# A change to a kernel

A Trainium2 kernel in raw Bass. Each change is traced through the code before it is run; then its result is given, and at the end why.

## The kernel

This version passes the check below. Parts that the changes do not touch are left out, as marked.

~~~python
from contextlib import ExitStack
import concourse.bass as bass
from concourse import mybir
P = 128
ALU = mybir.AluOpType
ACT = mybir.ActivationFunctionType
AX_X = mybir.AxisListType.X
F32 = mybir.dt.float32
F32R = mybir.dt.float32r
I16 = mybir.dt.int16
I32 = mybir.dt.int32
U8 = mybir.dt.uint8
# ... lines 13 to 22 stand in the diff
GANG = 4
# ... lines 24 to 31 stand in the diff
TRIPLE = 3
WIN = 32
FAR_WIN = 112
NODE_P = 125
# ... lines 36 to 39 left out
def gnn_kernel(nc, x, src, dst, edge_attr, edge_w, edge_b, root_w, root_b, gamma, beta, pred_w, pred_b, out):
    N, D = x.shape
    E, F = edge_attr.shape
    L = edge_w.shape[0]
    FD = F * D
    GE = P * TILES
    G = E // GE
    BODIES = G // SLOTS
    PER = N // NODE_P
    CHUNKS = PER // SUB
    CN = NODE_P * SUB
    NB = G * BLOCKS
    R = -(-NB // GANG)
# ... lines 53 to 65 stand in the diff
    with ExitStack() as ctx:
        def sb(name, shape, dt=F32):
            return ctx.enter_context(nc.sbuf_tensor(name, shape, dt))
        def ps(name, shape):
# ... lines 70 to 79 stand in the diff
        xw = [xbig[:, i * TILES * WIDTH:(i + 1) * TILES * WIDTH].rearrange("p (a b) -> p a b", b=WIDTH)
              for i in range(TRIPLE)]
        x_far = xbig[:, 0:RUN * WIDTH].rearrange("p (a b) -> p a b", b=WIDTH)
# ... lines 83 to 98 stand in the diff
        dst_rel = sb("dst_rel", [P, NB, RUN], I16)
        base_i = sb("base_i", [P, R], I32)
        base_f = sb("base_f", [P, R * GANG])
# ... lines 102 to 118 stand in the diff
        low_d = xbig[0:G, low_at + R * GANG:low_at + R * GANG + NB]
        apart_f = xbig[:, low_at + 2 * R * GANG:low_at + 3 * R * GANG]
        agg = sb("agg", [D, N + FAR_WIN])
        x_nm = xbig[0:NODE_P, 0:PER * D].rearrange("p (m d) -> p m d", d=D)
# ... lines 123 to 139 left out
        low_id_i = sb("low_id_i", [P, FOLD], I32)
        col = sb("col", [P, P])
        row = sb("row", [P, 1])
        ident = sb("ident", [P, P])
# ... lines 144 to 172 left out
        bank = [ps(f"bank{i}", [P, 512]) for i in range(8)]
# ... lines 174 to 180 left out
        p_sel = [bank[3 + i][:, 0:SELW] for i in range(BANKS)]
        p_t = [bank[i][0:NODE_P, 0:SUB * D].rearrange("p (m d) -> p m d", d=D) for i in range(TURNS)]
        WIDE = TILES * F
        assert PAIR * WIDE + FAR_WIN <= 512
        p_ea = [bank[7][:, i * WIDE:(i + 1) * WIDE].rearrange("p (j f) -> p j f", f=F) for i in range(PAIR)]
        p_col = bank[7][:, PAIR * WIDE:PAIR * WIDE + FAR_WIN]
# ... lines 187 to 192 left out
        s_iota = sem("iota_done")
# ... lines 194 to 201 left out
        s_table = sem("table_written")
# ... lines 203 to 210 left out
        s_sum = sem("layer_summed")
        s_diag = sem("norm_on_diagonals")
        s_norm = sem("norm_spread")
# ... lines 214 to 227 stand in the diff
        s_low = sem("low_onehot_ready")
        s_pick = sem("tile_picked")
        s_taken = sem("pick_taken")
        s_mask = sem("masks_ready")
        s_xg = sem("picks_summed")
        s_xc = sem("rows_copied")
# ... lines 234 to 270 left out
        def rounds_done(g):
            return R if g == G - 1 else BLOCKS * (g + 1) // GANG
        def rounds_of(g):
            return range(rounds_done(g - 1) if g else 0, rounds_done(g))
# ... lines 275 to 281 stand in the diff
            eng.sem_inc(s_mark, 1)
        def farthest(eng):
            eng.wait_ge(s_flag, 1)
            return eng.value_load(far_i[0:1, 0:1], min_val=0, max_val=N + WIN)
        @block.sync
        def _(sp):
            sp.dma_start(x_nm, x.rearrange("(p m) d -> p m d", m=PER)).then_inc(s_x, 16)
            sp.dma_start(w_all[:], edge_w.rearrange("l f (i o) -> (f i) l o", o=D)).then_inc(s_const, 16)
            sp.dma_start(eb_all[:], edge_b.rearrange("l (i o) -> i l o", o=D)).then_inc(s_const, 16)
            sp.dma_start(rw_all[:], root_w.rearrange("l i o -> i l o")).then_inc(s_const, 16)
            sp.dma_start(rb_all[:], root_b).then_inc(s_const, 16)
            sp.dma_start(gam[:], gamma).then_inc(s_const, 16)
            sp.dma_start(bet[:], beta).then_inc(s_const, 16)
            sp.dma_start(pw[:], pred_w).then_inc(s_const, 16)
# ... lines 296 to 311 stand in the diff
                    sp.dma_start(far_idx, src_b[bass.ds(n, 1), :, :].rearrange("n p j -> (n p) j")).then_inc(s_fload, 16)
                    sp.dma_start(far_ea, ea_b[bass.ds(n, 1), :, :, :].rearrange("n p j f -> (n p) j f")
                                 ).then_inc(s_fload, 16)
# ... lines 315 to 331 stand in the diff
                    load_keys(layer, 0, u)
                for b in range(1, BODIES):
                    for u in range(SLOTS):
                        load_edges(layer, b, u)
                        load_keys(layer, b, u)
                far = farthest(sp)
                with sp.If(far > WIN - 1):
                    load_far(layer)
# ... lines 340 to 345 stand in the diff
            for u in range(AHEAD):
                load_keys(0, 0, u)
            for layer in range(L - 1):
# ... lines 349 to 355 left out
            sp.wait_ge(s_bn, L)
            sp.dma_start(x_nm, x.rearrange("(p m) d -> p m d", m=PER)).then_inc(s_x, 16)
            sp.wait_ge(s_rows, L + 1)
            sp.dma_start(out.rearrange("(p m) d -> p m d", m=PER), rows).then_inc(s_out, 16)
            sp.wait_ge(s_out, 16)
        @block.gpsimd
        def _(pool):
            pool.iota(col_i[:], [[1, P]], base=0, channel_multiplier=0).then_inc(s_iota, 1)
            pool.iota(row_i[:], [[0, 1]], base=0, channel_multiplier=1).then_inc(s_iota, 1)
            for k in range(FOLD):
                pool.iota(low_id_i[:, k:k + 1], [[0, 1]], base=k * P, channel_multiplier=1).then_inc(s_iota, 1)
            def gather_far(layer):
                with pool.Fori(0, NB) as n:
                    pool.wait_ge(s_fload, (layer * NB + n) * 32 + 32)
# ... lines 370 to 375 left out
            def gather(layer):
                pool.wait_ge(s_table, layer * 16 + 16)
                apart(pool)
                for b in range(BODIES):
                    for u in range(SLOTS):
# ... lines 381 to 387 stand in the diff
                                out=xg[u][:, j, :], out_offset=None, in_=table[:, :],
                                in_offset=bass.IndirectOffsetOnAxis(ap=idx[u][:, j:j + 1], axis=0),
                            ).then_inc(s_gath[u], 16)
                far = farthest(pool)
                with pool.If(far > WIN - 1):
                    gather_far(layer)
                pool.sem_inc(s_mark, 1)
# ... lines 395 to 397 left out
        def _(dve):
            steps = [0]
            def step(ins):
                steps[0] += 1
                ins.then_inc(s_v, 1)
                dve.wait_ge(s_v, steps[0])
# ... lines 404 to 419 stand in the diff
            nc.vector.memset(agg[:, N:N + FAR_WIN], 0.0)
            nc.vector.memset(base_f[:, NB:R * GANG], float(-(1 << 14)))
            step(nc.vector.tensor_copy(row[:], row_i[:]))
            nc.vector.tensor_copy(p_col, col[:, 0:FAR_WIN]).then_inc(s_col, 1)
            nc.vector.tensor_scalar(ident[:], col[:], row[:, 0:1], None, ALU.is_equal).then_inc(s_ident, 1)
# ... lines 425 to 429 left out
            squares = (spread[0:NODE_P, :, :, :].rearrange("p a b c -> p (a b c)")[:, 0:PER * D]
                       .rearrange("p (m d) -> p m d", d=D))
            step(nc.vector.tensor_tensor(squares, rows, rows, ALU.mult))
            nc.vector.tensor_reduce(ln_v[:], squares, AX_X, ALU.add).then_inc(s_var, 1)
            dve.wait_ge(s_std, 1)
# ... lines 435 to 450 stand in the diff
            step(nc.vector.memset(ones[:], 1.0))
            dve.sem_inc(s_base, 1)
            dve.wait_ge(s_baseT, 1)
            nc.vector.tensor_reduce(low_c[:, 0:GANG], bank[0][0:G, 0:GANG * P].rearrange("g (c p) -> g c p", p=P), AX_X,
                                    ALU.min)
            step(nc.vector.tensor_reduce(low_c[:, GANG:BLOCKS], bank[2][0:G, 0:P], AX_X, ALU.min))
            for c in range(BLOCKS):
                last = nc.vector.tensor_scalar(low_d[:, c * G:(c + 1) * G], ident[0:G, 0:G], low_c[:, c:c + 1], None,
                                               ALU.mult)
            last.then_inc(s_base, 1)
# ... lines 461 to 467 left out
            for c in range(GANG):
                q = slice(c * WIN, (c + 1) * WIN)
                last = nc.vector.tensor_scalar(slide[q, :], apart_4[q, :, c], row[q, 0:1], float(-c * WIN), ALU.add, ALU.add)
# ... lines 471 to 494 left out
            def segments_far(layer):
                with dve.Fori(0, NB) as n:
                    m0 = layer * NB + n
                    done = m0 * (2 + 3 * FAR)
# ... lines 499 to 506 left out
                    with dve.Fori(0, FAR) as w:
# ... lines 508 to 518 left out
                        here = agg[:, bass.ds(base, FAR_WIN)]
                        dve.wait_ge(s_fmm, m + 1)
                        nc.vector.tensor_tensor(here, here, p_far_agg, ALU.add).then_inc(s_fadd, 1)
                        dve.wait_ge(s_fadd, m + 1)
                        apart(dve)
            def onehots(buf, rel):
                _, tiles, wide = buf.shape
# ... lines 526 to 528 left out
            def products(buf, rows_of, features):
                tiles = buf.shape[1]
                xj = rows_of.unsqueeze(2).to_broadcast([P, tiles, F, D])
                ef = features.unsqueeze(3).to_broadcast([P, tiles, F, D])
                return nc.vector.tensor_tensor(
# ... lines 534 to 546 stand in the diff
                dve.wait_ge(s_seg, k + CREDIT - 1)
                n = (b * SLOTS + u) * BLOCKS
                onehots(hot[k % PAIR][:], dst_rel[:, n:n + BLOCKS, :].rearrange("p n j -> p (n j)")).then_inc(s_hot, 1)
# ... lines 550 to 584 stand in the diff
                for r in rounds_of(g):
                    n = layer * R + r
                    if n >= SHIFTS:
                        dve.wait_ge(s_T, n - SHIFTS + 1)
                    nc.vector.tensor_scalar(merge[r % SHIFTS][:], p_col[:, 0:SPAN], slide[:, r:r + 1], None,
                                            ALU.is_equal).then_inc(s_merge, 1)
            def add_quad(layer, q):
# ... lines 592 to 594 left out
                for r, base in zip(rounds, bases):
                    here = agg[:, bass.ds(base, SPAN)]
                    dve.wait_ge(s_add, layer * R + r + CREDIT)
                    nc.vector.tensor_tensor(here, here, p_agg[r % QROUNDS], ALU.add).then_inc(s_add, 1)
# ... lines 599 to 605 left out
            def segments(layer):
# ... lines 607 to 633 left out
                dve.sem_inc(s_mark, 1)
# ... lines 635 to 641 left out
            for layer in range(L - 1):
                segments(layer)
                taken = [0]
                def link(ins):
                    taken[0] += 1
# ... lines 647 to 653 stand in the diff
                dve.wait_ge(s_stats, layer * CHUNKS + CHUNKS)
                apart(dve)
# ... lines 656 to 661 left out
                dve.sem_inc(s_bn, 1)
                nc.vector.tensor_scalar(bn_diag[:, 0:D], ident[0:D, 0:D], bn_a[:], None, ALU.mult)
                nc.vector.tensor_scalar(bn_diag[:, D:2 * D], ident[0:D, 0:D], bn_b[:], None,
                                        ALU.mult).then_inc(s_diag, 1)
# ... lines 666 to 674 left out
                nc.vector.tensor_scalar(rows, rows, 0.0, None, ALU.max).then_inc(s_rows, 1)
# ... lines 676 to 679 left out
            dve.sem_inc(s_bn, 1)
            dve.wait_ge(s_x, 32)
            for c, u, n in node_chunks(dve, (2 * L - 1) * CHUNKS):
                dve.wait_ge(s_root, n + (1 + CREDIT))
                nc.vector.tensor_tensor(rows[:, bass.ds(c * SUB, SUB), :], p_t[u % TURNS],
                                        x_nm[:, bass.ds(c * SUB, SUB), :], ALU.add).then_inc(s_node, 1)
            dve.wait_ge(s_node, 2 * L * CHUNKS + CREDIT)
            nc.vector.tensor_tensor(rows, rows, pb[:].unsqueeze(1).to_broadcast([NODE_P, PER, D]),
# ... lines 688 to 697 stand in the diff
                          dst_b[NB // 2:NB, :, :].rearrange("n p j -> p n j")).then_inc(s_dst, 16)
# ... lines 699 to 706 stand in the diff
                for u in range(SLOTS):
                    c = cb * SLOTS + u
                    act.wait_ge(s_chT, cb * SLOTS + (u + 1))
                    nc.scalar.activation(chunk_of(c), p_r[u % TURNS], ACT.Copy).then_inc(s_first, 1)
# ... lines 711 to 723 left out
            def copy_transposed(layer, g):
                for r in rounds_of(g):
                    if r % QROUNDS == 0 and layer + r:
                        act.wait_ge(s_mm, layer * QUADS + r // QROUNDS)
                    act.wait_ge(s_T, layer * R + r + 1)
                    nc.scalar.activation(zT[:, r % QROUNDS, :], p_zT, ACT.Copy)
                    nc.scalar.activation(zxT[:, r % QROUNDS, :], p_zxT, ACT.Copy).then_inc(s_zT, 1)
            def copy_segments_far(layer):
                with act.Fori(0, NB) as n:
                    with act.Fori(0, FAR) as w:
                        m = (layer * NB + n) * FAR + w
                        act.wait_ge(s_fseg, m + 1)
                        nc.scalar.activation(far_z, p_far, ACT.Copy).then_inc(s_fz, 1)
                        act.wait_ge(s_fT, m + 1)
                        nc.scalar.activation(far_zT[:], p_farT, ACT.Copy)
                        nc.scalar.activation(far_zxT[:], p_farxT, ACT.Copy).then_inc(s_fzT, 1)
            def compare_keys(layer, b, u, half, between=None):
# ... lines 741 to 749 stand in the diff
                    nc.scalar.activation(distance[f][:, 0:tiles.stop - tiles.start, :], key[u % KEYS][:, tiles, :], ACT.Abs,
                                         bias=low_id[:, f:f + 1]).then_inc(s_dist, 1)
                if between is not None:
                    copy_rounds(layer, between)
                for f in range(FOLD):
                    act.wait_ge(s_dist, before + f + 2)
                    nc.scalar.activation(low_hot[:, f, tiles, :], distance[f][:, 0:tiles.stop - tiles.start, :], ACT.Relu,
                                                bias=one[:], scale=-1.0).then_inc(s_dist, 1)
                act.wait_ge(s_dist, before + 2 * FOLD + 1)
                act.sem_inc(s_low, 1)
            def copy_picked_rows(layer, b, u):
# ... lines 761 to 772 stand in the diff
                for b, first, last in bodies(act):
                    for u in range(SLOTS):
# ... lines 775 to 788 left out
                act.sem_inc(s_mark, 1)
            for layer in range(L - 1):
                copy_segments(layer)
                for c, u, n in node_chunks(act, (layer * 2 + 1) * CHUNKS):
                    act.wait_ge(s_root, n + (1 + CREDIT))
                    nc.scalar.activation(rows[:, bass.ds(c * SUB, SUB), :], p_t[u % TURNS], ACT.Copy).then_inc(s_node, 1)
# ... lines 795 to 798 left out
            copy_segments(L - 1)
            act.wait_ge(s_bn, L)
# ... lines 801 to 820 stand in the diff
                    last = nc.tensor.transpose(to, low_p[:, c * G:(c + 1) * G], ident[:])
                last.then_inc(s_baseT, 1)
                pe.wait_ge(s_base, 2)
                nc.tensor.matmul(bank[1][:, 0:GANG * G], ones[0:G, :], low_d[:, 0:GANG * G], start=True, stop=True)
# ... lines 825 to 827 left out
                nc.tensor.transpose(bank[0][0:1, 0:P], far_p[:], ident[:]).then_inc(s_baseT, 1)
            for cb in range(CHUNKS // SLOTS):
                if cb == CHUNKS // SLOTS - 2:
                    find_bases()
                for u in range(SLOTS):
# ... lines 833 to 835 left out
                    for m in range(SUB):
                        last = nc.tensor.transpose(p_r[u % TURNS][:, m, :], stage[u][:, m, :],
# ... lines 838 to 848 left out
            def sum_tiles(g, buf, onehots):
                for j in range(RUN):
                    for a in range(BLOCKS):
                        n, t = g * BLOCKS + a, a * RUN + j
                        c = n % GANG
                        done = nc.tensor.matmul(p_z[n // GANG % PAIR][c * WIN:(c + 1) * WIN, :], onehots[:, t, :],
                                                buf[:, t, :], start=j == 0, stop=j == RUN - 1)
                return done
            def segment_sums_far(layer):
                with pe.Fori(0, NB) as n:
                    pe.wait_ge(s_fprod, layer * NB + n + 1)
                    apart(pe)
                    with pe.Fori(0, FAR) as w:
                        m = (layer * NB + n) * FAR + w
                        pe.wait_ge(s_fhot, m + 1)
                        for j in range(RUN):
                            last = nc.tensor.matmul(p_far, far_hot[:, j, :], x_far[:, j, :], start=j == 0,
                                                    stop=j == RUN - 1)
                        last.then_inc(s_fseg, 1)
                        pe.wait_ge(s_fz, m + 1)
                        nc.tensor.transpose(p_farT, far_z[:, D:D + FD], ident[0:FAR_WIN, 0:FAR_WIN])
                        nc.tensor.transpose(p_farxT, far_z[:, 0:D], ident[0:FAR_WIN, 0:FAR_WIN]).then_inc(s_fT, 1)
                        pe.wait_ge(s_fzT, m + 1)
                        nc.tensor.matmul(p_far_agg, w_now[:], far_zT[:], start=True, stop=False)
# ... lines 873 to 889 stand in the diff
                pe.wait_ge(s_z, n + 1)
                pe.wait_ge(s_merge, n + 1)
                if n:
                    pe.wait_ge(s_zT, n)
                pe.wait_ge(s_add, layer * R + r - r % QROUNDS + CREDIT)
                nc.tensor.matmul(p_zT, z[r % PAIR][:, D:D + FD], merge[r % SHIFTS][:], start=True, stop=True)
                nc.tensor.matmul(p_zxT, z[r % PAIR][:, 0:D], merge[r % SHIFTS][:], start=True, stop=True).then_inc(s_T, 1)
            def messages_of(layer, q):
                rounds = quad_rounds(q)
                count = len(rounds)
                pe.wait_ge(s_zT, layer * R + rounds[-1] + 1)
                for first in range(0, count, GANG):
                    some = range(first, min(first + GANG, count))
                    for q in some:
                        nc.tensor.matmul(p_agg[q], w_now[:], zT[:, q, :], start=True, stop=False)
                    for q in some:
                        last = nc.tensor.matmul(p_agg[q], eb_now[:], zxT[:, q, :], start=False, stop=True)
                last.then_inc(s_mm, 1)
            def segment_sums(layer):
                pe.wait_ge(s_nodes, layer + 1)
# ... lines 910 to 924 stand in the diff
                            if t == 7 and ended and ends_quad(g - 1):
                                messages_of(layer, (g - 1) // QUAD)
                        pe.wait_ge(s_hot, k + 1)
                        pe.wait_ge(s_xc, 2 * k + 2)
# ... lines 929 to 932 left out
                        sum_tiles(g, xw[k % TRIPLE], hot[k % PAIR]).then_inc(s_seg, 1)
# ... lines 934 to 940 left out
            for layer in range(L - 1):
                segment_sums(layer)
                pe.wait_ge(s_sum, layer + 1)
                for c, u, n in node_chunks(pe, (layer * 2 + 1) * CHUNKS):
                    pe.wait_ge(s_node, n + (CREDIT - 1))
                    apart(pe)
                    for m in range(SUB):
                        last = nc.tensor.transpose(p_t[u % TURNS][:, m, :], chunk_of(c)[:, m, :], ident[0:D, 0:D])
# ... lines 949 to 954 left out
            for c, u, n in node_chunks(pe, (2 * L - 1) * CHUNKS):
# ... lines 956 to 958 left out
                for m in range(SUB):
                    last = nc.tensor.matmul(p_t[u % TURNS][:, m, :], hT[u][:, m, :], pw[:], start=True, stop=True)
                last.then_inc(s_root, 1)
def kernel(**inputs):
# ... lines 963 to 975 left out
    for name, a in laid.items():
        a = _np.ascontiguousarray(a)
        arrays[f"in_{name}"] = a
        args.append(nc.dram_tensor(f"in_{name}", a.shape, _mybir.dt.from_np(a.dtype), kind="ExternalInput").ap())
# ... lines 980 to 983 left out
~~~

## The check

Each version is built for the chip and then run in the instruction-level simulator with its race detector on. The run must end, and the outputs must be finite and agree with the reference within bounds. A version can fail by a data race, a semaphore race, a deadlock, NaN or inf, wrong values, a read of memory that it has not written, or a refusal by the build. The simulator fills memory that was never written with NaN and refuses most reads of bytes that still belong to an earlier tile.

## Change 1, to the kernel above

~~~diff
--- before.py
+++ after.py
@@ -13,10 +13,12 @@
 TILES = 25
 RUN = 5
 BLOCKS = TILES // RUN
-PICKED = 10
-FETCHED = TILES - PICKED
+PICKS = (10,)
+MOST = max(PICKS)
 FOLD = 4
-FOLD_BITS = 2
+FINE = 28
+ROWS = 448
+PASSES = 2 * FOLD - 1
 BANKS = 4
 SLOTS = 5
 PAIR = 2
@@ -24,8 +26,7 @@
 SPAN = 100
 SHIFTS = 4
 QUAD = 4
-PARTS = (slice(0, 5), slice(5, 10))
-HALF = 5
+HALF = MOST - 5
 KEYS = 3
 TURNS = 3
 BREATH = 7
@@ -53,13 +54,24 @@
     QROUNDS = QUAD * BLOCKS // GANG
     FAR = -(-N // FAR_WIN)
     assert E == G * GE and G == BODIES * SLOTS and FD == P and D * (F + 1) <= 512
-    assert GANG * WIN == P and QROUNDS * SPAN <= 512 and FETCHED % RUN == PICKED % RUN == 0 and NB == BLOCKS * G
+    assert GANG * WIN == P and QROUNDS * SPAN <= 512 and NB == BLOCKS * G
     assert N == NODE_P * PER and PER == CHUNKS * SUB and CHUNKS % SLOTS == 0 and CN <= 512
-    FINE = -(-N // (P * FOLD))
     SELW = FINE * D
-    assert SELW <= 512
-    table = nc.dram_tensor("node_table", [N, D], F32, kind="Internal").ap()
-    keys = nc.dram_tensor("edge_keys", [G * PICKED, P], I16, kind="Internal").ap()
+    HALF_P = P // 2
+    PLACES = FINE * ROWS
+    assert SELW <= 512 and PLACES >= N and 2 * ROWS == PASSES * P
+    table = nc.dram_tensor("node_table", [PLACES, D], F32, kind="Internal").ap()
+    keys = nc.dram_tensor("edge_keys", [G, MOST * P], I16, kind="Internal").ap()
+    def picks(g):
+        return PICKS[g % len(PICKS)]
+    def fetches(g):
+        return TILES - picks(g)
+    def parts(g):
+        return slice(0, 5), slice(5, picks(g))
+    def total(of, k):
+        return k // G * sum(map(of, range(G))) + sum(map(of, range(k % G)))
+    def picks_before(k):
+        return total(picks, k)
     def blocks_of(a, tail=""):
         return a.rearrange(f"(n p j) {tail} -> n p j {tail}", p=P, j=RUN)
     src_b, dst_b, ea_b = blocks_of(src), blocks_of(dst), blocks_of(edge_attr, "f")
@@ -70,10 +82,9 @@
             return ctx.enter_context(nc.psum_tensor(name, shape, F32))
         def sem(name):
             return ctx.enter_context(nc.semaphore(name))
-        idx = [sb(f"idx{u}", [P, FETCHED], I32) for u in range(SLOTS)]
+        idx = [sb(f"idx{u}", [P, TILES - min(PICKS)], I32) for u in range(SLOTS)]
         ea = [sb(f"ea{u}", [P, TILES, F]) for u in range(SLOTS)]
         WIDTH = D + FD
-        TAKEN = slice(FETCHED, TILES)
         rows_room = sb("rows_room", [P, PER * D])
         rows = rows_room[0:NODE_P, :].rearrange("p (m d) -> p m d", d=D)
         xbig = sb("xbig", [P, TRIPLE * TILES * WIDTH])
@@ -83,16 +94,17 @@
         hot = [sb(f"hot{i}", [P, TILES, WIN]) for i in range(PAIR)]
         h_room = sb("h_room", [P, ROOM * SUB * NODE_P])
         xg = [sb(f"xg{u}", [P, TILES, D]) for u in range(SLOTS)]
-        key_all = sb("key_all", [P, KEYS, PICKED, P], I16)
+        key_all = sb("key_all", [P, KEYS, MOST, P], I16)
         key = [key_all[:, i, :, :] for i in range(KEYS)]
-        low_hot = sb("low_hot", [P, FOLD, PICKED, P], F32R)
+        low_hot = sb("low_hot", [P, FOLD, MOST, P], F32R)
         low_id = sb("low_id", [P, FOLD])
         distance = [sb(f"distance{i}", [P, HALF, P], mybir.dt.bfloat16) for i in range(FOLD)]
         one = sb("one", [P, 1])
-        fine = sb("fine", [P, G * PICKED], U8)
-        mask = [sb(f"mask{i}", [P, PICKED, FINE], U8) for i in range(PAIR)]
+        fine = sb("fine", [P, G, MOST], U8)
+        mask = [sb(f"mask{i}", [P, MOST, FINE], U8) for i in range(PAIR)]
         spread = sb("spread", [P, HALF, D, FINE])
-        nodes = [sb(f"nodes{i}", [P, FOLD, D, FINE], F32R) for i in range(2)]
+        nodes = sb("nodes", [P, PASSES, D, FINE], F32R)
+        pad = sb("pad", [PLACES - N, D])
         NODES = FOLD * SELW
         nodes_raw, nodes_cut = (xbig[:, i * NODES:(i + 1) * NODES].rearrange("p (k f d) -> p k f d", k=FOLD, d=D)
                                 for i in range(2))
@@ -102,17 +114,18 @@
         slide = sb("slide", [P, R])
         merge = [sb(f"merge{i}", [P, SPAN]) for i in range(SHIFTS)]
         far_i = sb("far_i", [P, 1], I32)
-        GP = G * PICKED
+        KEYED = MOST * P
         USED = max(PER * D, NODES)
-        assert FOLD == 1 << FOLD_BITS and G <= P and 2 * GP <= 2 * PICKED * P
-        assert GP <= HALF * SELW and PER * D <= HALF * SELW
-        src_pick = (key_all[:, 0:2, :, :].rearrange("p a t e -> p (a t e)").bitcast(I32)[:, 0:GP]
-                    .rearrange("p (g j) -> p g j", g=G))
-        key_f = spread[:].rearrange("p a b c -> p (a b c)")[:, 0:GP].rearrange("p (g j) -> p g j", g=G)
-        src_int = key_f.bitcast(I32)
+        assert G <= P and KEYED <= HALF * SELW and PER * D <= HALF * SELW
         key16 = key_all[0:G, KEYS - 1, :, :]
+        fine_f = spread[0:G, :, :, :].rearrange("p a b c -> p (a b c)")[:, 0:KEYED].rearrange("g (t p) -> g t p", p=P)
         low_at = max(USED + NB * RUN, 2 * NODES)
-        assert N + WIN < 1 << 15 and low_at + 3 * R * GANG <= TRIPLE * TILES * WIDTH
+        src_at = low_at + 3 * R * GANG
+        SOURCES = (BLOCKS - BLOCKS // 2) * RUN * P
+        assert N + WIN < 1 << 15 and src_at + SOURCES + KEYED <= TRIPLE * TILES * WIDTH
+        src_rows = xbig[0:G, src_at:src_at + SOURCES].bitcast(I32)
+        by_tile = src_rows.rearrange("g (a p j) -> g a j p", a=SOURCES // (RUN * P), j=RUN)
+        place = xbig[0:G, src_at + SOURCES:src_at + SOURCES + KEYED].rearrange("g (t p) -> g t p", p=P)
         dst_at = xbig[:, USED:USED + NB * RUN].rearrange("p (n j) -> p n j", j=RUN)
         low_p = xbig[:, low_at:low_at + NB]
         below_f = xbig[:, low_at:low_at + R * GANG]
@@ -214,14 +227,16 @@
         s_node = sem("chunk_done")
         s_idx = [sem(f"edges_loaded{u}") for u in range(SLOTS)]
         s_gath = [sem(f"gathered{u}") for u in range(SLOTS)]
-        s_src = sem("picked_sources_loaded")
-        s_keyf = sem("keys_in_float")
-        s_keyT = sem("keys_transposed")
+        s_src = sem("sources_loaded")
+        s_finef = sem("fine_places_in_float")
+        s_fineT = sem("fine_places_transposed")
+        s_fine = sem("fine_places_ready")
         s_key16 = sem("keys_in_int16")
+        s_pad = sem("padding_cleared")
+        s_padw = sem("padding_written")
         s_keyd = sem("keys_written")
         s_key = [sem(f"keys_loaded{u}") for u in range(SLOTS)]
         s_nload = sem("nodes_loaded")
-        s_tail = sem("tail_cleared")
         s_split = sem("upper_parts_ready")
         s_nodes = sem("nodes_split")
         s_dist = sem("distances_ready")
@@ -275,7 +290,9 @@
         def quad_rounds(q):
             return range(q * QROUNDS, min((q + 1) * QROUNDS, R))
         def landed(eng, layer, g):
-            eng.wait_ge(s_gath[g % SLOTS], (layer * BODIES + g // SLOTS + 1) * 16 * FETCHED)
+            done = sum(fetches(i) for i in range(g % SLOTS, g + 1, SLOTS))
+            every = sum(fetches(i) for i in range(g % SLOTS, G, SLOTS))
+            eng.wait_ge(s_gath[g % SLOTS], (layer * every + done) * 16)
         def ends_quad(g):
             return g % QUAD == QUAD - 1 or g == G - 1
         def apart(eng):
@@ -296,16 +313,16 @@
             sp.dma_start(pb[:], pred_b[None, :].to_broadcast([NODE_P, D])).then_inc(s_const, 16)
             def write_table(layer):
                 sp.wait_ge(s_rows, layer + 1)
-                sp.dma_start(table.rearrange("(p m) d -> p m d", m=PER), rows).then_inc(s_table, 16)
+                sp.dma_start(table[0:N, :].rearrange("(p m) d -> p m d", m=PER), rows).then_inc(s_table, 16)
                 sp.wait_ge(s_table, layer * 16 + 16)
-                sp.wait_ge(s_tail, layer + 1)
-                whole = N // P
-                by_block = table[0:whole * P, :].rearrange("(m p) d -> p m d", p=P)
-                for k in range(FOLD):
-                    count = len(range(k, whole, FOLD))
-                    sp.dma_start(nodes_raw[:, k, 0:count, :], by_block[:, k::FOLD, :]).then_inc(s_nload, 16)
-                sp.dma_start(nodes_raw[0:N - whole * P, whole % FOLD, whole // FOLD, :],
-                             table[whole * P:N, :]).then_inc(s_nload, 16)
+                sp.wait_ge(s_padw, 16)
+                by_row = table.rearrange("(r f) d -> r (f d)", f=FINE)
+                whole = (FOLD - 1) * P
+                sp.dma_start(nodes_raw[:, 0:FOLD - 1, :, :].rearrange("p k f d -> p k (f d)"),
+                             by_row[0:whole, :].rearrange("(k p) x -> p k x", p=P)).then_inc(s_nload, 16)
+                for i in range(2):
+                    sp.dma_start(nodes_raw[i * HALF_P:(i + 1) * HALF_P, FOLD - 1, :, :].rearrange("p f d -> p (f d)"),
+                                 by_row[whole:ROWS, :]).then_inc(s_nload, 16)
             def load_far(layer):
                 with sp.Fori(0, NB) as n:
                     sp.wait_ge(s_fgo, layer * NB + n + 1)
@@ -315,17 +332,17 @@
             def load_edges(layer, b, u):
                 sp.wait_ge(s_prod, layer * G + b * SLOTS + (u + 1))
                 n = (b * SLOTS + u) * BLOCKS
+                blocks = (TILES - min(PICKS)) // RUN
                 sp.dma_start(idx[u][:].rearrange("p (a j) -> p a j", j=RUN),
-                             src_b[n:n + FETCHED // RUN, :, :].rearrange("a p j -> p a j")).then_inc(s_idx[u], 16)
+                             src_b[n:n + blocks, :, :].rearrange("a p j -> p a j")).then_inc(s_idx[u], 16)
                 sp.dma_start(ea[u][:].rearrange("p (a j) f -> p a (j f)", j=RUN),
                              ea_b[n:n + BLOCKS, :, :, :].rearrange("a p j f -> p a (j f)")).then_inc(s_idx[u], 16)
             def load_keys(layer, b, u):
                 sp.wait_ge(s_keyd, 16)
                 sp.wait_ge(s_low, (layer * G + b * SLOTS) * 2 + (2 * u + 2 * CREDIT - 2))
-                sp.dma_start(
-                    key[u % KEYS][:].rearrange("p t e -> p (t e)"),
-                    keys[bass.ds((b * SLOTS + u) * PICKED, PICKED), :].rearrange("(a t) e -> a (t e)", a=1)
-                    .to_broadcast([P, PICKED * P])).then_inc(s_key[u], 16)
+                g = b * SLOTS + u
+                sp.dma_start(key[u % KEYS][:, 0:picks(g), :].rearrange("p t e -> p (t e)"),
+                             keys[g:g + 1, 0:picks(g) * P].to_broadcast([P, picks(g) * P])).then_inc(s_key[u], 16)
             AHEAD = 2
             def load_others(layer):
                 for u in range(AHEAD, SLOTS):
@@ -340,6 +357,8 @@
                 sp.sem_inc(s_mark, 1)
             for u in range(SLOTS):
                 load_edges(0, 0, u)
+            sp.wait_ge(s_pad, 1)
+            sp.dma_start(table[N:PLACES, :], pad[:]).then_inc(s_padw, 16)
             sp.dma_start(dst_at.bitcast(I32)[:, 0:NB // 2, :],
                          dst_b[0:NB // 2, :, :].rearrange("n p j -> p n j")).then_inc(s_dst, 16)
             write_table(0)
@@ -381,7 +400,7 @@
                         pool.wait_ge(s_idx[u], (layer * BODIES + b) * 32 + 32)
                         pool.wait_ge(s_seg, layer * G + b * SLOTS + (u + 1))
                         apart(pool)
-                        for j in range(FETCHED):
+                        for j in range(fetches(b * SLOTS + u)):
                             if j == BREATH and b * SLOTS + u:
                                 landed(pool, layer, b * SLOTS + u - 1)
                             pool.indirect_dma_start(
@@ -404,16 +423,15 @@
             dve.sem_inc(s_dist, 1)
             for _ in range(2 * CREDIT):
                 dve.sem_inc(s_low, 1)
-            for _ in range(PICKED):
-                dve.sem_inc(s_taken, 1)
-            def clear_tail():
-                nc.vector.memset(nodes_raw[:, :, N // (P * FOLD):FINE, :], 0.0).then_inc(s_tail, 1)
             for _ in range(CREDIT):
                 dve.sem_inc(s_prod, 1)
                 dve.sem_inc(s_add, 1)
                 dve.sem_inc(s_node, 1)
             dve.wait_ge(s_iota, 2 + FOLD)
             nc.vector.tensor_scalar(low_id[:], low_id_i[:], -1.0, None, ALU.mult)
+            twin = slice(HALF_P, P), slice(FOLD - 1, FOLD)
+            nc.vector.tensor_scalar(low_id[twin], low_id_i[twin], -1.0, float(HALF_P), ALU.mult, ALU.add)
+            nc.vector.memset(pad[:], 0.0).then_inc(s_pad, 1)
             nc.vector.memset(one[:], 1.0)
             nc.vector.tensor_copy(col[:], col_i[:])
             nc.vector.memset(eps[:], EPS)
@@ -435,16 +453,33 @@
             step(nc.vector.reciprocal(ln_r[:], ln_v[:]))
             ln_rb = ln_r[:].unsqueeze(2).to_broadcast([NODE_P, PER, D])
             step(nc.vector.tensor_tensor(rows, rows, ln_rb, ALU.mult))
-            clear_tail()
             nc.vector.tensor_scalar(rows, rows, 0.0, None, ALU.max).then_inc(s_rows, 1)
-            dve.wait_ge(s_src, 32)
-            step(nc.vector.tensor_scalar(src_int, src_pick, 7 + FOLD_BITS, None, ALU.logical_shift_right))
-            step(nc.vector.tensor_copy(fine[:].rearrange("p (g j) -> p g j", g=G), src_int))
-            step(nc.vector.tensor_scalar(src_int, src_pick, P * FOLD - 1, None, ALU.bitwise_and))
-            nc.vector.tensor_copy(key_f, src_int).then_inc(s_keyf, 1)
-            for c in range(PICKED):
-                dve.wait_ge(s_keyT, c + 1)
-                nc.vector.tensor_copy(key16[:, c, :], bank[c % 2][0:G, 0:P]).then_inc(s_key16, 1)
+            dve.wait_ge(s_src, 16)
+            spans = [(slice(0, 2 * RUN), by_tile[:, SOURCES // (RUN * P) - 2:, :, :].rearrange("g a j p -> g a j p"), RUN)]
+            if MOST > 2 * RUN:
+                spans.append((slice(2 * RUN, MOST), by_tile[:, 0:1, 2 * RUN - MOST:, :], MOST - 2 * RUN))
+            def cells(of, tiles, j):
+                return of[:, tiles, :].rearrange("g (a j) p -> g a j p", j=j)
+            for tiles, numbers, j in spans:
+                last = nc.vector.tensor_scalar(cells(place.bitcast(I32), tiles, j), numbers, 1.0 / FINE, 0.5 / FINE - 0.5,
+                                               ALU.mult, ALU.add)
+            step(last)
+            step(nc.vector.tensor_scalar(fine_f, place.bitcast(I32), float(FINE), None, ALU.mult))
+            for tiles, numbers, j in spans:
+                last = nc.vector.tensor_tensor(cells(fine_f, tiles, j), numbers, cells(fine_f, tiles, j), ALU.subtract)
+            step(last)
+            step(nc.vector.tensor_scalar(fine_f, fine_f, float(FINE), None, ALU.is_ge))
+            nc.vector.tensor_tensor(key16, fine_f, place.bitcast(I32), ALU.add).then_inc(s_key16, 1)
+            dve.wait_ge(s_key16, 1)
+            step(nc.vector.tensor_scalar(place, key16, float(FINE), None, ALU.mult))
+            for tiles, numbers, j in spans:
+                last = nc.vector.tensor_tensor(cells(fine_f, tiles, j), numbers, cells(place, tiles, j), ALU.subtract)
+            last.then_inc(s_finef, 1)
+            for c in range(-(-MOST // GANG)):
+                some = min(GANG, MOST - c * GANG)
+                dve.wait_ge(s_fineT, c + 1)
+                nc.vector.tensor_copy(fine[:, :, c * GANG:c * GANG + some].rearrange("p g t -> p t g"),
+                                      bank[c][:, 0:some * G].rearrange("p (t g) -> p t g", g=G)).then_inc(s_fine, 1)
             dve.wait_ge(s_dst, 32)
             step(nc.vector.tensor_copy(dst_at, dst_at.bitcast(I32)))
             step(nc.vector.tensor_reduce(low_p, dst_at, AX_X, ALU.min))
@@ -534,13 +569,17 @@
                     buf[:, :, D:D + FD].rearrange("p j (f d) -> p j f d", d=D), xj, ef, ALU.mult)
             def split_nodes(layer):
                 dve.wait_ge(s_keyd, 16)
-                dve.wait_ge(s_nload, (layer + 1) * (16 * (FOLD + 1)))
+                dve.wait_ge(s_nload, (layer + 1) * (16 * 3))
                 nc.vector.tensor_scalar(nodes_cut.bitcast(I32), nodes_raw.bitcast(I32), -(1 << 12), None,
                                         ALU.bitwise_and).then_inc(s_split, 1)
                 dve.wait_ge(s_split, layer + 1)
-                upper, lower = (nodes[i][:].rearrange("p k d f -> p k f d") for i in (1, 0))
-                nc.vector.tensor_copy(upper, nodes_cut)
-                nc.vector.tensor_tensor(lower, nodes_raw, nodes_cut, ALU.subtract).then_inc(s_nodes, 1)
+                by_place = nodes[:].rearrange("p k d f -> p k f d")
+                lower, upper = (by_place[:, i:PASSES - 1:2, :, :] for i in (0, 1))
+                nc.vector.tensor_copy(upper, nodes_cut[:, 0:FOLD - 1, :, :])
+                nc.vector.tensor_copy(by_place[0:HALF_P, PASSES - 1, :, :], nodes_cut[0:HALF_P, FOLD - 1, :, :])
+                nc.vector.tensor_tensor(lower, nodes_raw[:, 0:FOLD - 1, :, :], nodes_cut[:, 0:FOLD - 1, :, :], ALU.subtract)
+                nc.vector.tensor_tensor(by_place[HALF_P:P, PASSES - 1, :, :], nodes_raw[HALF_P:P, FOLD - 1, :, :],
+                                        nodes_cut[HALF_P:P, FOLD - 1, :, :], ALU.subtract).then_inc(s_nodes, 1)
                 dve.wait_ge(s_nodes, layer + 1)
             def compare_targets(layer, b, u):
                 k = layer * G + b * SLOTS + u
@@ -550,35 +589,40 @@
             def set_masks(layer, b, u):
                 k = layer * G + b * SLOTS + u
                 g = b * SLOTS + u
-                dve.wait_ge(s_taken, k * PICKED)
+                n = picks(g)
+                if k > 1:
+                    dve.wait_ge(s_taken, picks_before(k - 1))
                 nc.vector.tensor_tensor(
-                    mask[k % PAIR][:], p_col[:, 0:FINE].unsqueeze(1).to_broadcast([P, PICKED, FINE]),
-                    fine[:, g * PICKED:(g + 1) * PICKED].unsqueeze(2).to_broadcast([P, PICKED, FINE]),
+                    mask[k % PAIR][:, 0:n, :], p_col[:, 0:FINE].unsqueeze(1).to_broadcast([P, n, FINE]),
+                    fine[:, g, 0:n].unsqueeze(2).to_broadcast([P, n, FINE]),
                     ALU.is_equal).then_inc(s_mask, 1)
             def take_picks(layer, b, u, half):
                 k = layer * G + b * SLOTS + u
-                t0, t1 = PARTS[half].start, PARTS[half].stop
+                part = parts(k % G)[half]
+                t0, t1 = part.start, part.stop
+                before, fetched = picks_before(k), fetches(k % G)
                 dve.wait_ge(s_mask, k + 1)
                 dve.wait_ge(s_xg, k * 2 + half)
                 for t in range(t0, t1):
-                    dve.wait_ge(s_pick, k * PICKED + t + (1 + PICKED))
+                    dve.wait_ge(s_pick, before + t + 1)
                     nc.vector.tensor_tensor(
                         spread[:, t - t0, :, :],
                         mask[k % PAIR][:, t, :].unsqueeze(1).to_broadcast([P, D, FINE]),
-                        p_sel[t % BANKS].rearrange("p (d f) -> p d f", d=D), ALU.mult).then_inc(s_taken, 1)
-                dve.wait_ge(s_taken, k * PICKED + (t1 + PICKED))
-                nc.vector.tensor_reduce(xg[u % SLOTS][:, FETCHED + t0:FETCHED + t1, :],
+                        p_sel[(before + t) % BANKS].rearrange("p (d f) -> p d f", d=D), ALU.mult).then_inc(s_taken, 1)
+                dve.wait_ge(s_taken, before + t1)
+                nc.vector.tensor_reduce(xg[u % SLOTS][:, fetched + t0:fetched + t1, :],
                                         spread[:, 0:t1 - t0, :, :], AX_X, ALU.add).then_inc(s_xg, 1)
             def multiply_picked(layer, b, u):
                 k = layer * G + b * SLOTS + u
                 dve.wait_ge(s_ea, k + 1)
                 dve.wait_ge(s_xg, k * 2 + 2)
                 dve.wait_ge(s_seg, k + CREDIT - 2)
-                products(xw[k % TRIPLE][:, TAKEN, :], xg[u][:, TAKEN, :], p_ea[k % PAIR][:, TAKEN, :])
+                taken = slice(fetches(k % G), TILES)
+                products(xw[k % TRIPLE][:, taken, :], xg[u][:, taken, :], p_ea[k % PAIR][:, taken, :])
             def multiply_fetched(layer, b, u):
                 k = layer * G + b * SLOTS + u
                 landed(dve, layer, b * SLOTS + u)
-                here = slice(0, FETCHED)
+                here = slice(0, fetches(k % G))
                 products(xw[k % TRIPLE][:, here, :], xg[u][:, here, :],
                          p_ea[k % PAIR][:, here, :]).then_inc(s_prod, 1)
             def set_merges(layer, g):
@@ -647,7 +691,6 @@
                     ins.then_inc(s_v, 1)
                     dve.wait_ge(s_v, layer * BN_STEPS + (steps[0] + taken[0]))
                 dve.sem_inc(s_sum, 1)
-                clear_tail()
                 for c, u, n in node_chunks(dve, (layer * 2 + 1) * CHUNKS):
                     nc.vector.bn_stats(bn_s[:, bass.ds(c, 1), :].rearrange("d c s -> d (c s)"),
                                        agg[:, bass.ds(c * CN, CN)]).then_inc(s_stats, 1)
@@ -688,10 +731,7 @@
                                     ALU.add).then_inc(s_rows, 1)
         @block.scalar
         def _(act):
-            for i in range(PICKED // RUN):
-                act.dma_start(src_pick[:, :, i * RUN:(i + 1) * RUN],
-                              src_b.rearrange("(g a) p j -> a p g j", a=BLOCKS)[FETCHED // RUN + i, :, :, :]
-                              ).then_inc(s_src, 16)
+            act.dma_start(src_rows, src.rearrange("(g e) -> g e", g=G)[:, GE - SOURCES:GE]).then_inc(s_src, 16)
             act.wait_ge(s_var, 1)
             nc.scalar.activation(ln_v[:], ln_v[:], ACT.Sqrt, bias=eps[0:NODE_P, :], scale=1.0 / D).then_inc(s_std, 1)
             act.dma_start(dst_at.bitcast(I32)[:, NB // 2:NB, :],
@@ -699,8 +739,8 @@
             act.wait_ge(s_rows, 1)
             for cb in range(CHUNKS // SLOTS):
                 if cb == 1:
-                    act.wait_ge(s_key16, PICKED)
-                    act.dma_start(keys.rearrange("(c q) p -> q c p", q=G), key16).then_inc(s_keyd, 16)
+                    act.wait_ge(s_key16, 1)
+                    act.dma_start(keys, key16.rearrange("g t p -> g (t p)")).then_inc(s_keyd, 16)
                 for u in range(SLOTS):
                     c = cb * SLOTS + u
                     nc.scalar.activation(stage[u], rows[:, bass.ds(c * SUB, SUB), :], ACT.Copy).then_inc(s_stage, 1)
@@ -741,9 +781,10 @@
                 body = layer * BODIES + b + u // SLOTS
                 k = layer * G + b * SLOTS + u
                 u = u % SLOTS
-                tiles = PARTS[half]
+                tiles = parts(k % G)[half]
                 act.wait_ge(s_key[u], body * 16 + 16)
-                act.wait_ge(s_pick, k * PICKED + tiles.stop)
+                if k:
+                    act.wait_ge(s_pick, picks_before(k - 1) + parts((k - 1) % G)[half].stop)
                 before = k * (4 * FOLD) + half * 2 * FOLD
                 act.wait_ge(s_dist, before + 1)
                 for f in range(FOLD):
@@ -761,12 +802,13 @@
                 k = layer * G + b * SLOTS + u
                 act.wait_ge(s_xg, k * 2 + 2)
                 act.wait_ge(s_seg, k + CREDIT - 2)
-                nc.scalar.activation(xw[k % TRIPLE][:, TAKEN, 0:D], xg[u][:, TAKEN, :], ACT.Copy).then_inc(s_xc, 1)
+                taken = slice(fetches(k % G), TILES)
+                nc.scalar.activation(xw[k % TRIPLE][:, taken, 0:D], xg[u][:, taken, :], ACT.Copy).then_inc(s_xc, 1)
             def copy_fetched_rows(layer, b, u):
                 k = layer * G + b * SLOTS + u
                 landed(act, layer, b * SLOTS + u)
-                nc.scalar.activation(xw[k % TRIPLE][:, 0:FETCHED, 0:D], xg[u][:, 0:FETCHED, :],
-                                     ACT.Copy).then_inc(s_xc, 1)
+                here = slice(0, fetches(k % G))
+                nc.scalar.activation(xw[k % TRIPLE][:, here, 0:D], xg[u][:, here, :], ACT.Copy).then_inc(s_xc, 1)
             def copy_segments(layer):
                 for u, half in ((0, 0), (0, 1), (1, 0), (1, 1)):
                     compare_keys(layer, 0, u, half)
@@ -801,20 +843,17 @@
             normed(2 * L - 1, chunk=chunk_of)
         @block.tensor
         def _(pe):
-            for _ in range(PICKED):
-                pe.sem_inc(s_pick, 1)
             for _ in range(CREDIT):
                 pe.sem_inc(s_root, 1)
                 pe.sem_inc(s_seg, 1)
             pe.wait_ge(s_ident, 1)
-            pe.wait_ge(s_keyf, 1)
-            flat = key_f.rearrange("p g j -> p (g j)")
-            for c in range(PICKED):
-                if c >= 2:
-                    pe.wait_ge(s_key16, c - 1)
-                nc.tensor.transpose(bank[c % 2][0:G, 0:P], flat[:, c * G:(c + 1) * G], ident[:]).then_inc(s_keyT, 1)
+            pe.wait_ge(s_finef, 1)
+            for c in range(-(-MOST // GANG)):
+                for t in range(c * GANG, min(c * GANG + GANG, MOST)):
+                    last = nc.tensor.transpose(bank[c][:, t % GANG * G:(t % GANG + 1) * G], fine_f[:, t, :], ident[0:G, 0:G])
+                last.then_inc(s_fineT, 1)
             def find_bases():
-                pe.wait_ge(s_key16, PICKED)
+                pe.wait_ge(s_fine, -(-MOST // GANG))
                 pe.wait_ge(s_base, 1)
                 for c in range(BLOCKS):
                     to = bank[0][0:G, c * P:(c + 1) * P] if c < GANG else bank[2][0:G, 0:P]
@@ -873,17 +912,16 @@
                         nc.tensor.matmul(p_far_agg, eb_now[:], far_zxT[:], start=False, stop=True).then_inc(s_fmm, 1)
             def pick(layer, b, u, t):
                 k = layer * G + b * SLOTS + u
-                for half, tiles in enumerate(PARTS):
+                for half, tiles in enumerate(parts(k % G)):
                     if t == tiles.start:
                         pe.wait_ge(s_low, k * 2 + (half + 1 + 2 * CREDIT))
-                before = t - BANKS if t >= BANKS else max(range(t, PICKED, BANKS)) - PICKED
-                pe.wait_ge(s_taken, k * PICKED + (before + 1 + PICKED))
-                for f in range(FOLD):
-                    for i in (1, 0):
-                        last = nc.tensor.matmul(
-                            p_sel[t % BANKS], low_hot[:, f, t, :],
-                            nodes[i][:, f, :, :].rearrange("p d f -> p (d f)"),
-                            start=(f, i) == (0, 1), stop=(f, i) == (FOLD - 1, 0))
+                place_in_all = picks_before(k) + t
+                if place_in_all >= BANKS:
+                    pe.wait_ge(s_taken, place_in_all - BANKS + 1)
+                for i in range(PASSES):
+                    last = nc.tensor.matmul(
+                        p_sel[place_in_all % BANKS], low_hot[:, i // 2, t, :],
+                        nodes[:, i, :, :].rearrange("p d f -> p (d f)"), start=i == 0, stop=i == PASSES - 1)
                 last.then_inc(s_pick, 1)
             def transpose_round(layer, r):
                 n = layer * R + r
@@ -910,15 +948,15 @@
                 apart(pe)
                 pe.wait_ge(s_node, (layer * 2 + 1) * CHUNKS + CREDIT)
                 apart(pe)
-                for t in range(PICKED):
+                for t in range(picks(0)):
                     pick(layer, 0, 0, t)
                 for b, first, last in bodies(pe):
                     for u in range(SLOTS):
                         g = b * SLOTS + u
                         k = layer * G + g
                         ended = list(rounds_of(g - 1)) if g else []
-                        for t in range(PICKED):
-                            if not (last and u == SLOTS - 1):
+                        for t in range(MOST):
+                            if not (last and u == SLOTS - 1) and t < picks(g + 1):
                                 pick(layer, b, u + 1, t)
                             if t in (1, 3) and t // 2 < len(ended):
                                 transpose_round(layer, ended[t // 2])
~~~

### Trace

1. Hunks in order.
- Constants: PICKS=(10,), MOST=10, FINE=28, ROWS=448, PASSES=7, HALF=5.
- `table` grows to PLACES=12544 rows; `keys` becomes [G, 1280]; helpers picks, parts, picks_before.
- Buffers: `fine` [P,G,10], one `nodes` [P,7,D,28], new `pad`; `src_rows` and `place` inside xbig; `fine_f` inside spread.
- Semaphores: s_finef, s_fineT, s_fine, s_pad, s_padw added; s_tail removed.
- `landed`, idx, load_edges, load_keys, gather: counts through functions.
- write_table: three loads into nodes_raw; a DMA of `pad` into `table[N:PLACES]`.
- DVE: credits on s_taken and clear_tail removed; low_id twin; key and fine arithmetic; split_nodes; set_masks, take_picks.
- ACT: source load, keys store, compare_keys wait.
- PE: credits on s_pick removed; transposes into bank 0..2; pick with 7 passes.

2. Sizes. N is not printed. The old FINE is ceil(N/512); SELW=28*D ≤ 512 with FD=128 gives D=16 at most, SELW=448. N=125*PER, CHUNKS a multiple of 5, N ≤ 12544 point to N=12500, old FINE 25, `pad` [44,16]. 2*448=896=7*128 holds. Pad partitions ≤128 holds for that N. `low_at` = at least 2*NODES=3584; SOURCES=(5-2)*5*128=1920; KEYED=1280. xbig has 3*25*144=10800 columns. With old asserts G ≤128 and 2*10G ≤ 2560; the new assert needs 5G*5+1792+3*4R+3200 ≤ 10800, about 40G ≤ 5808, true for any G ≤128 (5120). SBUF: `nodes` goes from 2*4*400*4=12800 to 7*448*4=12544 bytes, spread grows 960 bytes, nodes shrinks 256; small growth, total cannot be formed.

3. Table layout. Node n sits at row n//28, place n%28. `by_row[0:384]` goes to nodes_raw[p,k] as row 128k+p; rows 384..447 go to both halves of k=3. All of nodes_raw is written, three DMAs, matched by `16 * 3` in split_nodes. Rows N..12543 are written by the pad DMA, ordered by `dve memset ... s_pad`, `sp.wait_ge(s_pad, 1)`, and `sp.wait_ge(s_padw, 16)` before the loads. The memset follows only the iota wait, so SP does not block for ever.

4. low_id twin. `low_id[:]` is written by one tensor_scalar, then `low_id[twin]` (partitions 64..127, column 3) is written by the next, with no step between them. Is this an unordered write-after-write? Both read low_id_i, neither reads low_id. The Trainium skill, "PSUM — Partial Sum Buffer", states that VectorE's queue is strict FIFO; its "VectorE: DVE Perf Modes" warns about read-after-write on one engine and says nothing of write-after-write. The two instructions overlap in 64 fp32 elements, with no semaphore and no instruction between. The code elsewhere puts `step` or a self-wait between dependent DVE instructions. The consecutive VectorE writes without a wait in the printed code (`low_c[:, 0:GANG]` then `low_c[:, GANG:BLOCKS]`, `low_d` by c, `bn_diag` halves, `slide[q, :]`, the new by_place writes) all touch disjoint bytes. This pair is the only printed overlap of two VectorE writes with no wait: FIFO order fixes the start, and no line fixes that the first write lands before the second. The pair runs once on every schedule. The suspicion stays open. Values if ordered: for p=64, -(384+64)+64=-384, as wanted.

5. Passes. by_place index 0,2,4 lower, 1,3,5 upper for k=0..2; index 6 holds upper on 0..63 and lower on 64..127. `low_hot[:, i // 2]` gives f=0,0,1,1,2,2,3. For key 400, f=3 is hot on partitions 16 and 80, sum upper+lower. Correct. The last tensor_tensor has inputs both starting at partition 64; legal.

6. Key arithmetic. place=int(n/28+0.5/28-0.5). Rounding to nearest gives floor: n=27 gives 0.482→0, n=28 gives 0.518→1. Truncation gives floor or floor-1: n=28→0, remainder 28, `is_ge` adds 1; n=0 gives -0.48→0. Either way key16=n//28, fine=n%28. Each read-after-write has `step` or `wait_ge(s_key16, 1)`. Write-after-read: `place` is rewritten after s_key16 is waited. `fine_f` overwrites `squares` bytes in spread after steps following the s_var reduce. by_tile blocks 1..2 of the last three blocks are blocks 3,4, tiles 15..24, layout a,p,j matching `blocks_of`. Mixed I32/fp32/I16 operands: the old code converted only through tensor_copy; whether the builder takes them in tensor_tensor is not shown.

7. Aliases in xbig. `src_rows` starts above low_at, above x_nm (USED) and nodes_cut, so the early ACT load meets no other writer. xw covers it later; products and ACT copies come after s_xg, long after the DVE reads. key16 aliases key[2]; load_keys waits s_keyd 16. spread is rewritten by take_picks after DVE waited s_fineT 3, so the transposes have read fine_f.

8. PSUM banks at start. PE writes bank 0 (4G ≤512 columns), 1, 2 (two tiles); DVE reads bank c after s_fineT c+1, while PE writes c+1, a different bank. `find_bases` waits s_fine 3. What about the chunk transposes into p_r that follow directly, before find_bases? The old code had DVE reading banks 0,1 at the same point; the new code adds bank 2 and lets PE finish all transposes without waiting on DVE. The bank of p_r and the waits at lines 833 to 835 are left out, so this cannot be decided. Formerly PE waited s_key16 up to 8, with two copies still open, so a collision was avoided by bank choice or hidden waits; bank 2 is the new exposure.

9. s_pick and s_taken without credits. pick place q waits s_taken q-3: q=4 waits 1, the read of bank 3 by place 0. k=1,t=0: q=10, p_sel[2], waits 7, place 6 used p_sel[2]. take_picks uses (before+t)%4, the same. `s_pick, before+t+1` equals the old value minus credit 10. compare_keys old: 10k+stop with credit, i.e. 10(k-1)+stop real; new the same. set_masks: old real 10(k-1); new picks_before(k-1)=10(k-1). Deadlock from changed banks? At q=10, t=0 the old wait was real 10+(-2)+1=9; new 7 is weaker. At t=2, old before=6-10=-4, real 7; new q=12 waits 9, stronger. At t=3, old 8, new 10. Both are takes of group k-1's second half, which need picks already issued and s_xg, s_mask; DVE's order (lines 607 to 633) is left out, but old t=1 already waited real 10. No new cycle.

10. landed: per slot (layer*BODIES+g//5+1)*15*16, equal to the old. At the last g the guard `not (last and u == SLOTS - 1)` comes before `picks(g+1)`, which is then not evaluated. Removed clear_tail took s_tail only. The nodes_raw load after layer end formerly waited s_tail too, raised after s_sum; it still waits s_rows layer+1, which comes later on DVE. ACT's wait `s_key16, 1` matches the single increment.

11. Weighing. Values, counts and space check out. The overlapping back-to-back writes to low_id in step 4 occur on every schedule, at the start, with no wait between them, and rank first. The bank 2 exposure in step 8 is possible and is also a race. A build refusal over mixed dtypes rests on unseen behaviour. The forecast is a data race.

Verdict before the run: it fails with a data race (chance of passing: 42 in 100).

### Result

The version failed with a data race.

~~~text
RaceCondition: Single-core race (core 0)
WRITE(low_id) without proper synchronization with prior op WRITE(low_id) which is DVE instruction #1, but this WRITE is only synchronized with DVE instructions through #0.
Prior Instruction I-20993 : DVE TensorScalarPtr wait:S[iota_done]>=6 out=[dt.float32@low_id_set:[[4, 128], [1, 4]]] in=[dt.int32@low_id_i_set:[[4, 128], [1, 4]], -1] op0=AluOpType.mult reverse0=False op1=AluOpType.bypass reverse1=False apply_transpose=False is_tensor_scalar_addr=False is_scalar_tensor_tensor=False is_tensor_tensor_scan=False negate_second_output=False 
Current Instruction I-20994 : DVE TensorScalarPtr out=[dt.float32@low_id_set+259:[[4, 64], [1, 1]]] in=[dt.int32@low_id_i_set+259:[[4, 64], [1, 1]], -1, 64] op0=AluOpType.mult reverse0=False op1=AluOpType.add reverse1=False apply_transpose=False is_tensor_scalar_addr=False is_scalar_tensor_tensor=False is_tensor_tensor_scan=False negate_second_output=False 
~~~

## Trying a fix

Step 4 found this: DVE instruction #1 writes all of `low_id`, and the `low_id[twin]` write, 64 partitions from +259, is synchronized only through #0. The repair completes the first write before the second; `step` does so, and its own counter absorbs the addition.

~~~diff
--- before.py
+++ after.py
@@ -429,5 +429,5 @@
                 dve.sem_inc(s_node, 1)
             dve.wait_ge(s_iota, 2 + FOLD)
-            nc.vector.tensor_scalar(low_id[:], low_id_i[:], -1.0, None, ALU.mult)
+            step(nc.vector.tensor_scalar(low_id[:], low_id_i[:], -1.0, None, ALU.mult))
             twin = slice(HALF_P, P), slice(FOLD - 1, FOLD)
             nc.vector.tensor_scalar(low_id[twin], low_id_i[twin], -1.0, float(HALF_P), ALU.mult, ALU.add)
~~~

`step` makes DVE wait on `s_v` for the full `low_id` write before the twin overwrites it. Later steps count from `steps[0]`, and `link` includes that value, so the counts should stay consistent, and no space is added. The other consecutive writes checked are disjoint. The remaining risk is a second fault hidden by this early stop, such as an error in the bank 2 transposes or rounding of the places. A pass is more likely. Chance of passing: 81 in 100.

The patched version passed the check.

The run confirms that ordering the full `low_id` write before the `twin` write closes the fault, and that no second one stood behind it in the check; the patched version was not run on a chip. It cures the fault: the wait guards exactly the overlapping pair. It gives up only the back-to-back issue of the two instructions, once, at the start, and keeps the whole change. The printed code shows no further place to mend.

## Why change 1 failed

The deciding rule comes from the message: a VectorE write to bytes that an earlier VectorE instruction wrote must be synchronized with that instruction; queue order does not count. Before the change, the full `low_id[:]` write was the only printed writer of `low_id`, so it had nothing to be ordered against.

Harm on a chip is not settled: the Trainium skill, "VectorE: DVE Perf Modes", reports stale data for a same-engine read-after-write, while this pair is a write-after-write.

The trace in hindsight. Step 4 decided it: the overlap of 64 elements and the missing wait hold.

Step 6 is false in "the old code converted only through tensor_copy": the old `tensor_scalar(low_id[:], low_id_i[:], ...)` reads I32 and writes fp32, and the old `set_masks` gives `tensor_tensor` an fp32 `p_col` with U8 `fine` and `mask`.

Step 8 (bank 2) rested on left-out lines; steps 9 and 11 partly too. The patched version keeps the bank 2 transposes and the mixed-dtype operands of step 6, so neither fails the check; that settles nothing about the chip.

To carry over. When two instructions on one engine write the same buffer and no wait covers the first before the second, check whether the two output patterns overlap. For the writes of two VectorE instructions the race detector wants either a semaphore wait that covers the first or an explicit drain between them, or disjoint bytes.
